# A change to a kernel

A Trainium2 kernel in raw Bass. Each change is traced through the code before it is run; then its result is given, and at the end why.

## The inputs

The reference program's inputs, by name, type and shape:

~~~text
x: float32 [8, 1024, 128]
adj: float32 [1024, 1024]
L0_gnn_W1: float32 [256, 128]
L0_gnn_b1: float32 [256]
L0_gnn_g1: float32 [256]
L0_gnn_be1: float32 [256]
L0_gnn_W2: float32 [128, 256]
L0_gnn_b2: float32 [128]
L0_gnn_g2: float32 [128]
L0_gnn_be2: float32 [128]
L1_gnn_W: float32 [128, 128]
L1_gnn_b_lin: float32 [128]
L1_gnn_b: float32 [128]
L2_gnn_W1: float32 [128, 128]
L2_gnn_b1: float32 [128]
L2_gnn_W2: float32 [128, 128]
L2_gnn_b2: float32 [128]
L3_gnn_W: float32 [128, 128]
L3_gnn_a: float32 [256, 1]
~~~

## The kernel

This version passes the check below. Parts that the changes do not touch are left out, as marked.

~~~python
from contextlib import ExitStack, contextmanager
import concourse.bass as bass
from concourse import mybir
ALU = mybir.AluOpType
ACT = mybir.ActivationFunctionType
F32 = mybir.dt.float32
BF16 = mybir.dt.bfloat16
AX_X = mybir.AxisListType.X
P = 128
N = 1024
NT = N // P
RETIRED = []
# ... lines 13 to 29 left out
def build_constants(nc, S):
    with semaphore(nc, "filled") as filled, semaphore(nc, "selected") as selected, nc.Block() as block:
        @block.gpsimd
        def _(pool):
            nc.gpsimd.memset(S["ident"][:, :], 0.0).then_inc(filled, 1)
            nc.gpsimd.memset(S["ones"][:, :], 1.0).then_inc(filled, 1)
# ... lines 36 to 39 left out
            nc.gpsimd.tensor_copy(S["ident16"][:, :], S["ident"][:, :]).then_inc(filled, 1)
# ... lines 41 to 47 left out
def build_laplacian(nc, S, gcn=False):
    A, L, ident = S["adj"], S["L"], S["ident"]
    with ExitStack() as ctx:
        tag = "g" if gcn else "l"
        sem = lambda n: ctx.enter_context(semaphore(nc, tag + n))
        turned = [ctx.enter_context(nc.psum_tensor(f"{tag}lap_turned{k}", [P, 2, 512], F32)) for k in range(2)]
        drow = ctx.enter_context(nc.psum_tensor(tag + "lap_drow", [P, 2, 512], F32))
        st = ctx.enter_context(nc.sbuf_tensor(tag + "lap_stat", [P, 12, NT], F32))
        junk = ctx.enter_context(nc.sbuf_tensor(tag + "lap_junk", [P, N], F32))
        dg = ctx.enter_context(nc.sbuf_tensor(tag + "lap_diag", [P, NT, P], F32))
        rows, cols, diag, deg, root, rinv, tmp, half, pos, dd = (st[:, i, :] for i in range(10))
        tr_done, tr_copied, summed, deg_ready, root_ready, dg_ready, row_ready = map(
# ... lines 60 to 73 left out
                last = nc.tensor.matmul(drow[:, t // 4, (t % 4) * P:(t % 4) * P + P], S["ones"][:, :], dg[:, t, :],
                                        start=True, stop=True)
            last.then_inc(row_ready, 1)
        @block.scalar
        def _(act):
            for t in range(NT):
                act.wait_ge(tr_done, t + 1)
                nc.scalar.activation(L[:, t, :], turned[t % 2][:, :, :].rearrange("p a c -> p (a c)"), ACT.Copy).then_inc(tr_copied, 1)
            act.wait_ge(deg_ready, 1)
            nc.scalar.activation(root, deg, ACT.Sqrt).then_inc(root_ready, 1)
        @block.vector
        def _(dve):
# ... lines 86 to 91 left out
            for t in range(NT):
                link(nc.vector.tensor_tensor_reduce(out=junk[:, 0:P], in0=A[:, t, t * P:(t + 1) * P], in1=ident[:, :], scale=1.0,
                                                    scalar=0.0, op0=ALU.mult, op1=ALU.add, accum_out=diag[:, t:t + 1]))
            dve.wait_ge(tr_copied, NT)
            link(nc.vector.reduce_sum(cols, L[:, :, :], axis=AX_X))
            link(nc.vector.tensor_tensor(tmp, rows, cols, ALU.add))
            link(nc.vector.tensor_tensor(S["deg"][:, :], tmp, diag, ALU.subtract))
# ... lines 99 to 102 left out
            dve.wait_ge(root_ready, 1)
            link(nc.vector.reciprocal(rinv, root))
            link(nc.vector.tensor_tensor(tmp, deg, rinv, ALU.mult))
            link(nc.vector.tensor_tensor(tmp, tmp, root, ALU.add))
            link(nc.vector.tensor_scalar(tmp, tmp, 0.5, None, ALU.mult))
            link(nc.vector.reciprocal(rinv, tmp))
            link(nc.vector.tensor_tensor(rinv, rinv, pos, ALU.mult))
            link(nc.vector.tensor_scalar(half, rinv, 1.0 if gcn else -0.5, None, ALU.mult))
            for t in range(NT):
                nc.vector.tensor_scalar(dg[:, t, :], ident[:, :], rinv[:, t:t + 1], None, ALU.mult).then_inc(dg_ready, 1)
            link(nc.vector.tensor_tensor(dd, rinv, rinv, ALU.mult))
            link(nc.vector.tensor_tensor(dd, dd, S["deg"][:, :], ALU.mult))
            link(nc.vector.tensor_scalar(dd, dd, -1.0, None, ALU.add))
            dve.wait_ge(row_ready, 1)
            for t in range(NT):
                if gcn:
                    own = L[:, t, t * P:(t + 1) * P]
                    link(nc.vector.tensor_tensor(own, own, ident[:, :], ALU.add))
                else:
                    link(nc.vector.tensor_tensor(L[:, t, :], L[:, t, :], A[:, t, :], ALU.add))
                link(nc.vector.scalar_tensor_tensor(out=L[:, t, :], in0=L[:, t, :], scalar=half[:, t:t + 1],
                                                    in1=drow[:, :, :].rearrange("p a c -> p (a c)"), op0=ALU.mult, op1=ALU.mult))
                if gcn:
                    continue
# ... lines 127 to 133 stand in the diff
    with ExitStack() as ctx:
# ... lines 135 to 156 stand in the diff
        bodies = [(0, 0, 1, 1, NB_P), (0, 1, LP - 1, 0, NB_P)] + [(b, 0, LP, 0, NB_P) for b in range(1, NT - 1)] \
            + [(NT - 1, 0, LP - 1, 0, NB_P), (NT - 1, LP - 1, 1, 0, NB_P - 1)]
        last_body = len(bodies) - 1
# ... lines 160 to 190 stand in the diff
                    pn = it + panels_before[k]
                    pe.wait_ge(window_ready, pn + 1)
# ... lines 193 to 220 stand in the diff
                            pe.wait_ge(turned_copied, pn * 2 + 2)
                        if i >= 4:
                            pe.wait_ge(updated, it * per_chunks[k] + (before(per_chunks, k) + i - 2))
# ... lines 224 to 239 stand in the diff
                    pn = it + panels_before[k]
                    r0 = it * NB_P + it0 * NB_P
                    i0 = it * NB_P + (b * P + it0 * NB_P)
# ... lines 243 to 260 stand in the diff
                        act.wait_ge(turned, pn * 2 + 1)
                        for h in range((T + 3) // 4):
                            w = min(4, T - 4 * h) * P
                            last = nc.scalar.activation(PTa[:, (b + 4 * h) * P:(b + 4 * h) * P + w], ring[h][:, 0:w], ACT.Copy)
                        last.then_inc(turned_copied, 1)
# ... lines 266 to 283 stand in the diff
                with dve.Fori(0, cnt) as it:
                    pn = it + panels_before[k]
                    k0 = [0]
                    base = before(per_links, k)
                    def mark(ins):
                        k0[0] += 1
                        ins.then_inc(chain, 1)
                        return k0[0]
                    def after(m):
                        dve.wait_ge(chain, it * per_links[k] + (base + m))
# ... lines 294 to 371 stand in the diff
                    dve.wait_ge(turned, pn * 2 + 2)
                    for h in range((T + 3) // 4):
                        w = min(4, T - 4 * h) * P
                        last = V_.tensor_copy(PTb[:, (b + 4 * h) * P:(b + 4 * h) * P + w], ring[2 + h][:, 0:w])
                    last.then_inc(turned_copied, 1)
                    for i, (m, c0, w) in enumerate(chunks(b)):
                        dve.wait_ge(prod_ready, it * per_chunks[k] + (before(per_chunks, k) + i + 1))
                        a = A[:, b + m, b * P + c0:b * P + c0 + w]
                        V_.tensor_tensor(a, a, ring[i % 4][:, 0:w], ALU.add).then_inc(updated, 1)
                    dve.wait_ge(saved, pn * 4 + 5)
            b = NT - 1
            total_rows = before(per_rows, len(bodies))
            L_ = NB_P - 1
# ... lines 385 to 402 stand in the diff
EPS = 1e-5
NB = 8
D = 128
GR = NB * NT
def flat(ap):
    return ap.rearrange("p a c -> p (a c)")
def norm_relu(nc, S, tag):
    x, h = S["x"], S["h"]
    with ExitStack() as ctx:
        sem = lambda n: ctx.enter_context(semaphore(nc, f"ln{tag}_" + n))
        sb = lambda n, s: ctx.enter_context(nc.sbuf_tensor(f"ln{tag}_" + n, s, F32))
        tot = sb("tot", [P, GR]); mean = sb("mean", [P, GR]); ss = sb("ss", [P, GR]); var = sb("var", [P, GR])
        root = sb("root", [P, GR]); inv = sb("inv", [P, GR]); sq = sb("sq", [P, 2, NT, D])
        chain, centred, squared, summed, var_ready, root_ready = map(
            sem, ("chain", "centred", "squared", "summed", "var_ready", "root_ready"))
        block = ctx.enter_context(nc.Block())
        bc = lambda a, k=D: a.unsqueeze(2).broadcast_to([P, a.shape[1], k])
        @block.scalar
        def _(act):
            for b in range(NB):
                act.wait_ge(centred, b + 1)
                if b >= 2:
# ... lines 425 to 427 left out
            nc.scalar.activation(root[:, :], var[:, :], ACT.Sqrt).then_inc(root_ready, 1)
        @block.vector
        def _(dve):
# ... lines 431 to 436 left out
            link(V.reduce_sum(tot[:, :], x[:, :, :], axis=AX_X))
# ... lines 438 to 441 left out
            for b in range(NB):
                g = slice(b * NT, (b + 1) * NT)
                V.tensor_tensor(h[:, g, :], x[:, g, :], bc(mean[:, g]), ALU.subtract).then_inc(centred, 1)
# ... lines 445 to 449 left out
            dve.wait_ge(root_ready, 1)
# ... lines 451 to 455 left out
            for b in range(NB):
                g = slice(b * NT, (b + 1) * NT)
                V.scalar_tensor_tensor(out=h[:, g, :], in0=h[:, g, :], scalar=0.0, in1=bc(inv[:, g]), op0=ALU.max, op1=ALU.mult).then_inc(chain, 1)
# ... lines 459 to 473 left out
def gcn_layer(nc, S, prm):
    x, h, aT = S["x"], S["h"], S["aT"]
    F2, CH, NC = 2, 512, 2 * NB
    with ExitStack() as ctx:
        sem = lambda n: ctx.enter_context(semaphore(nc, "gcn_" + n))
        sb = lambda n, s: ctx.enter_context(nc.sbuf_tensor("gcn_" + n, s, F32))
# ... lines 480 to 483 left out
        inv = sb("inv", [P, F2]); sc = sb("sc", [P, F2]); bi = sb("bi", [P, F2])
# ... lines 485 to 502 left out
        def _(pool):
            pool.sem_inc(agg_done, 2)
            with pool.Fori(0, NB) as b:
                pool.wait_ge(agg_done, 2 * b + 2)
                nc.gpsimd.tensor_copy(hb[:, :, :], h[:, bass.ds(b * NT, NT), :]).then_inc(hb_ready, 1)
        @block.tensor
        def _(pe):
            pe.wait_ge(loaded, 176)
            for f in range(F2):
                nc.tensor.transpose(psT[0][:, f, :], w1[:, f, :], S["ident"][:, :]).then_inc(w_turned, 1)
                nc.tensor.transpose(psT[0][:, 2 + f, :], w2[:, f * P:(f + 1) * P], S["ident"][:, :]).then_inc(w_turned, 1)
            pe.wait_ge(w_ready, 2)
# ... lines 515 to 538 left out
                    last = nc.tensor.transpose(psT[i % 2][:, s, :], z[:, 0, i * CH + s * P:i * CH + (s + 1) * P], S["ident"][:, :])
                last.then_inc(t_done, 1)
        def evac(act, i):
            act.wait_ge(o_done, i + 1)
            nc.scalar.activation(z[:, 0, i * CH:(i + 1) * CH], psZ[i % 4][:, :], ACT.Identity, bias=vec2[:, 0, 0:1]).then_inc(o_copied, 1)
        @block.scalar
        def _(act):
# ... lines 546 to 548 left out
            with act.Fori(0, NB) as b:
                for c in range(2):
                    act.wait_ge(agg_done, 2 * b + (c + 3))
                    act.wait_ge(z_done, 4 * b + (2 * c + 2))
                    nc.scalar.activation(ag[:, c, :], psA[c][:, :], ACT.Copy).then_inc(agg_copied, 1)
                for c in range(2):
                    for f in range(F2):
                        act.wait_ge(z_done, 4 * b + (2 * c + f + 5))
                        nc.scalar.activation(z[:, f, bass.ds(b * N + c * CH, CH)], psZ[2 * c + f][:, :], ACT.Identity,
                                             bias=vec[:, 0, f:f + 1]).then_inc(z_copied, 1)
            act.wait_ge(var_ready, 1)
            nc.scalar.activation(root[:, :], var[:, :], ACT.Sqrt).then_inc(root_ready, 1)
            act.wait_ge(aff_ready, 2)
            for i in range(NC):
                for f in range(F2):
                    zc = z[:, f, i * CH:(i + 1) * CH]
                    nc.scalar.activation(zc, zc, ACT.Relu, bias=bi[:, f:f + 1], scale=sc[:, f:f + 1]).then_inc(relu_done, 1)
# ... lines 566 to 618 left out
def attention_layer(nc, S, prm, dot):
    x, h, adj, ident = S["x"], S["h"], S["adj"], S["ident"]
    tag = "dot_" if dot else "gat_"
    T = NT
    with ExitStack() as ctx:
        sem = lambda n: ctx.enter_context(semaphore(nc, tag + n))
        sb = lambda n, s: ctx.enter_context(nc.sbuf_tensor(tag + n, s, F32))
        ps = lambda n, s: ctx.enter_context(nc.psum_tensor(tag + n, s, F32))
# ... lines 627 to 629 left out
        tiny = sb("tiny", [P, 1]); mx = sb("mx", [P, NT]); nm = sb("nm", [P, NT]); sm = sb("sm", [P, NT]); ri = sb("ri", [P, NT]); s1 = sb("s1", [P, NT]); s2 = sb("s2", [P, N])
# ... lines 631 to 657 left out
        def _(pe):
# ... lines 659 to 661 left out
            with pe.Fori(0, NB) as b:
# ... lines 663 to 681 left out
                def turn(t):
                    pe.wait_ge(ex_ready, b * T + (t + 1))
                    for k in range(2):
                        if t:
                            pe.wait_ge(p_copied, b * (2 * T) + (2 * t - 1 + k))
                        for u in range(4):
                            last = nc.tensor.transpose(psP[k][:, u * P:(u + 1) * P], pr[:, t % 2, (4 * k + u) * P:(4 * k + u + 1) * P], ident[:, :])
                        last.then_inc(p_turned, 1)
# ... lines 690 to 747 left out
        def _(dve):
# ... lines 749 to 753 left out
                V.tensor_scalar(rep[:, :], S["ones"][:, :], cols[:, 1:2], None, ALU.mult).then_inc(rep_ready, 1)
# ... lines 755 to 757 left out
            with dve.Fori(0, NB) as b:
# ... lines 759 to 771 left out
                def process(t):
# ... lines 773 to 782 left out
                    else:
# ... lines 784 to 788 left out
                        V.tensor_tensor_reduce(out=st, in0=m[:, :], in1=adj[:, t, :], scale=1.0, scalar=-3e38, op0=ALU.add, op1=ALU.max,
                                               accum_out=mx[:, t:t + 1]).then_inc(z_read, 1)
# ... lines 791 to 807 left out
def spectral_layer(nc, S, prm):
    x, h, U, UT = S["x"], S["h"], S["U"], S["UT"]
    with ExitStack() as ctx:
        sem = lambda n: ctx.enter_context(semaphore(nc, "spec_" + n))
        sb = lambda n, s: ctx.enter_context(nc.sbuf_tensor("spec_" + n, s, F32))
        ps = lambda n, s: ctx.enter_context(nc.psum_tensor("spec_" + n, s, F32))
# ... lines 814 to 899 left out
                    last = nc.tensor.transpose(pst[t % 4][:, s // 4, (s % 4) * P:(s % 4 + 1) * P], src[:, s, t * P:(t + 1) * P], S["ident"][:, :])
# ... lines 901 to 911 left out
def back_transform(nc, S):
    V_, U = S["V"], S["U"]
    with ExitStack() as ctx:
        sem = lambda n: ctx.enter_context(semaphore(nc, "bt_" + n))
        sb = lambda n, s: ctx.enter_context(nc.sbuf_tensor("bt_" + n, s, F32))
# ... lines 917 to 922 left out
        ident = S["ident"]
# ... lines 924 to 1026 left out
PTS = 7
GRP = 8
KEEP = 1e-20
def eigenvalues(nc, S):
    dB, eB, nep, ne2p, lam, ident = S["dB"], S["eB"], S["nep"], S["ne2p"], S["lam"], S["ident"]
    HP = P // 2
    M = N // 2
    B = 2 * NT
    W = B * PTS
    NG = M // GRP
    with ExitStack() as ctx:
        sem = lambda n: ctx.enter_context(semaphore(nc, "ev_" + n))
        sb = lambda n, s, d=F32: ctx.enter_context(nc.sbuf_tensor("ev_" + n, s, d))
# ... lines 1040 to 1050 left out
        chain, tables, sgn_done, sgn_free, counted, cleared, swapped, middle_ready, signs_ready, folded, halves_counted = map(
# ... lines 1052 to 1191 left out
def eigenvectors(nc, S):
    dB, nep, ne2p, lam, Y = S["dB"], S["nep"], S["ne2p"], S["lam"], S["Y"]
    with ExitStack() as ctx:
        sem = lambda n: ctx.enter_context(semaphore(nc, "vec_" + n))
        sb = lambda n, s, d=F32: ctx.enter_context(nc.sbuf_tensor("vec_" + n, s, d))
# ... lines 1197 to 1199 left out
        UN = 32
        fixed = lambda i: f[:, i * UN * NT:(i + 1) * UN * NT].rearrange("p (s t) -> p s t", t=NT)
        dF, dT, pF, pT = (fixed(i) for i in range(4)); eF = sb("eF", [P, UN]); eT = sb("eT", [P, UN])
        chain, norm_ready, root_ready = map(sem, ("chain", "norm_ready", "root_ready"))
        sg = sb("sign", [P, 10, NT]); eS = sb("eS", [P, 64]); thr = sb("thr", [P, 64]);
# ... lines 1205 to 1213 left out
        def _(dve):
# ... lines 1215 to 1223 left out
            for rnd in range(2):
# ... lines 1225 to 1227 left out
                with dve.Fori(0, N // UN) as it:
                    i0 = it * UN
                    j0 = it * (-UN) + (N - UN)
# ... lines 1231 to 1236 left out
                    rows = lambda arr, i: arr[:, :, bass.ds(i, UN)].rearrange("p t s -> p s t")
# ... lines 1238 to 1340 left out
            s_, lv, tm = sg[:, 1, :], sg[:, 2, :], sg[:, 3, :]
# ... lines 1342 to 1359 left out
def program(nc, x, adj, prm, out):
    RETIRED.clear()
    with ExitStack() as ctx:
        sb = lambda n, s, d=F32: ctx.enter_context(nc.sbuf_tensor(n, s, d))
        mat = lambda n, k=N: nc.sbuf_tensor(n, [P, NT, k], F32)
        S = {"ident": sb("ident", [P, P]), "ident16": sb("ident16", [P, P], BF16), "ones": sb("ones", [P, P]), "deg": sb("deg", [P, NT]),
             "x": sb("x", [P, GR, D])}
# ... lines 1367 to 1440 left out
~~~

## The check

Each version is built for the chip and then run in the instruction-level simulator with its race detector on. The run must end, and the outputs must be finite and agree with the reference within bounds. A version can fail by a data race, a semaphore race, a deadlock, NaN or inf, wrong values, a read of memory that it has not written, or a refusal by the build. The simulator fills memory that was never written with NaN and refuses most reads of bytes that still belong to an earlier tile.

## Change 1, to the kernel above

~~~diff
--- before.py
+++ after.py
@@ -127,7 +127,8 @@
                 link(nc.vector.scalar_tensor_tensor(out=L[:, t, t * P:(t + 1) * P], in0=ident[:, :], scalar=dd[:, t:t + 1],
                                                     in1=L[:, t, t * P:(t + 1) * P], op0=ALU.mult, op1=ALU.add))
 NB_P = 16
-PADC = 144
+PADC = 64
+XC = N + 49
 def tridiagonalise(nc, S):
     A, V, ident, ones = S["L"], S["V"], S["ident"], S["ones"]
     dB, eB, hinv = S["dB"], S["eB"], S["hinv"]
@@ -135,22 +136,27 @@
         sem = lambda n: ctx.enter_context(semaphore(nc, "tri_" + n))
         sb = lambda n, s, d=F32: ctx.enter_context(nc.sbuf_tensor("tri_" + n, s, d))
         ps = lambda n, s: ctx.enter_context(nc.psum_tensor("tri_" + n, s, F32))
-        x = sb("x", [P, NT]); xm = sb("xm", [P, NT]); x2 = sb("x2", [P, NT]); x3 = sb("x3", [P, NT]); x4 = sb("x4", [P, NT])
-        vh = sb("vh", [P, NT]); vm = sb("vm", [P, NT]); g0 = sb("g0", [P, NT]); Bn = sb("Bn", [P, NT]); fB = sb("fB", [P, NT])
-        rowsum = sb("rowsum", [P, NT]); corr = sb("corr", [P, NT]); t1 = sb("t1", [P, NT]); z = sb("z", [P, NT]); q0 = sb("q0", [P, NT]); q = sb("q", [P, NT])
-        part = sb("part", [P, 2]); kp = sb("kp", [P, 2]); tt = sb("tt", [P, 2]); mu = sb("mu", [P, 1]); tiny = sb("tiny", [P, 1])
-        sc = sb("sc", [P, 16]); pair = sb("pair", [P, 2]); inv = sb("inv", [P, 2])
+        xm = sb("xm", [P, NT]); vm = sb("vm", [P, NT]); x2 = sb("x2", [P, NT]); x3 = sb("x3", [P, NT])
+        gx = sb("gx", [P, NT]); Bn = sb("Bn", [P, NT]); fB = sb("fB", [P, NT])
+        rowsum = sb("rowsum", [P, NT]); corr = sb("corr", [P, NT]); t1 = sb("t1", [P, NT]); z = sb("z", [P, NT]); q = sb("q", [P, NT])
+        q0S = sb("q0S", [P, NB_P, NT]); part = sb("part", [P, 1]); kp = sb("kp", [P, 1]); mu = sb("mu", [P, 1]); tiny = sb("tiny", [P, 1])
+        sg = sb("sg", [P, 1]); rt = sb("rt", [P, 1]); S2 = sb("S2", [P, 1]); fl = sb("fl", [P, NB_P]); s4 = sb("s4", [P, NB_P])
+        pair = sb("pair", [P, NB_P, 2]); inv = sb("inv", [P, 2])
         prodb = sb("prodb", [P, NT * 32]); prodc = sb("prodc", [P, NT * 32]); tr = sb("tr", [P, NT * 32])
-        Cw = sb("Cw", [P, NT, NB_P]); Hw = sb("Hw", [P, NB_P, NT]); Mw = sb("Mw", [P, NB_P, NT])
-        neS = sb("neS", [P, NB_P]); tauS = sb("tauS", [P, NB_P]); dS = sb("dS", [P, NB_P]); DS = sb("DS", [P, N])
-        low = sb("low", [P, P])
+        Cw = sb("Cw", [P, NT, NB_P]); Hw = sb("Hw", [P, NB_P, NT]); Mw = sb("Mw", [P, NB_P, NT]); hot2 = sb("hot2", [P, NB_P]); half_M = sb("half_M", [P, NB_P, NT])
+        eS = sb("eS", [P, NB_P]); tauS = sb("tauS", [P, NB_P]); dS = sb("dS", [P, NB_P]); DS = sb("DS", [P, N])
+        low = sb("low", [P, P]); half = sb("half", [P, P])
         PTa, PTb = (S["Y"][:, k, :] for k in range(2))
         ybank = ps("y", [P, 512]); rbank = ps("r", [P, 512]); kbank = ps("k", [P, 512])
         ring = [ps(f"ring{k}", [P, 512]) for k in range(4)]
-        y = ybank[:, 0:(NT + 1) * 32]; tot = kbank[:, 0:2]; kc = kbank[:, 32:34]
-        names = ("x_ready", "parts_ready", "tot_ready", "root_ready", "rows_ready", "mv_ready", "kc_parts", "kc_ready", "panel_done", "saved",
+        y = ybank[:, 0:NT * 32]; coefs = ybank[:, 288:320]; rows = rbank[:, 0:32]; sigma = rbank[:, 64:65]
+        pivot = lambda s: rbank[:, 128 + 2 * s:130 + 2 * s]
+        kc = lambda s: kbank[:, 2 * s:2 * s + 2]
+        names = ("x_ready", "norm_part", "norm_ready", "pivot_ready", "root_ready", "rows_ready", "coefs_ready", "mv_ready", "xm_ready", "inv_ready", "vm_ready",
+                 "v_ready", "w_ready", "kappa_part", "kappa_ready", "z_ready", "c_ready", "scalars_ready", "saved",
                  "window_ready", "turned", "turned_copied", "prod_ready", "updated", "chain", "start_ready", "low_ready", "last_ready")
-        (x_ready, parts_ready, tot_ready, root_ready, rows_ready, mv_ready, kc_parts, kc_ready, panel_done, saved,
+        (x_ready, norm_part, norm_ready, pivot_ready, root_ready, rows_ready, coefs_ready, mv_ready, xm_ready, inv_ready, vm_ready,
+         v_ready, w_ready, kappa_part, kappa_ready, z_ready, c_ready, scalars_ready, saved,
          window_ready, turned, turned_copied, prod_ready, updated, chain, start_ready, low_ready, last_ready) = (sem(n) for n in names)
         block = ctx.enter_context(nc.Block())
         LP = P // NB_P
@@ -160,31 +166,46 @@
         def chunks(b):
             T = NT - b
             return [(m, c0, min(512, T * P - c0)) for m in range(T) for c0 in range(0, T * P, 512)]
-        per_links = [sum(22 + 4 * (s > 0) for s in range(bd[3], bd[4])) for bd in bodies]
+        per_links = [sum(11 + 6 * (s > 0) for s in range(bd[3], bd[4])) + 1 for bd in bodies]
         per_rows = [sum(s > 0 for s in range(bd[3], bd[4])) for bd in bodies]
         per_steps = [bd[4] - bd[3] for bd in bodies]
         per_chunks = [len(chunks(bd[0])) if k != last_body else 0 for k, bd in enumerate(bodies)]
         count = [bd[2] for bd in bodies]
         before = lambda per, k: sum(per[i] * count[i] for i in range(k))
         panels_before = [sum(count[:k]) for k in range(len(bodies))]
-        def head(bank, k):
-            return bank[:, 0:2 * NB_P].rearrange("p (f s) -> p f s", f=2)
-        def panel(b, r):
-            return A[:, b:NT, N + r * 32:N + r * 32 + 32].rearrange("p t (f s) -> p t f s", f=2)
-        def swapped(b):
-            return A[:, b:NT, N + 16:N + 48].rearrange("p t (f s) -> p t f s", f=2)
+        xcol = lambda b: A[:, b:NT, XC:XC + 1].rearrange("p t o -> p (t o)")
+        vcol = lambda b, s: A[:, b:NT, N + s:N + s + 1].rearrange("p t o -> p (t o)")
+        wcol = lambda b, s: A[:, b:NT, N + 16 + s:N + 17 + s].rearrange("p t o -> p (t o)")
+        v_w = lambda b: A[:, b:NT, N:N + 32].rearrange("p t (f s) -> p t f s", f=2)
         @block.gpsimd
         def _(pool):
             nc.gpsimd.memset(low[:, :], 1.0).then_inc(low_ready, 1)
             nc.gpsimd.memset(Mw[:, :, :], 1.0).then_inc(low_ready, 1)
+            nc.gpsimd.memset(half_M[:, :, :], 0.5).then_inc(low_ready, 1)
             nc.gpsimd.memset(Hw[:, :, :], 0.0).then_inc(low_ready, 1)
+            nc.gpsimd.memset(half[:, :], 0.5).then_inc(low_ready, 1)
             nc.gpsimd.memset(A[:, :, N:N + PADC], 0.0).then_inc(low_ready, 1)
-            pool.wait_ge(low_ready, 4)
+            pool.wait_ge(low_ready, 6)
             nc.gpsimd.affine_select(out=low[:, :], in_=low[:, :], compare_op=ALU.is_gt, fill=0.0, base=0,
                                     pattern=[[-1, P]], channel_multiplier=1).then_inc(low_ready, 1)
+            for k, (b, it0, cnt, s0, s1) in enumerate(bodies):
+                T = NT - b
+                with pool.Fori(0, cnt) as it:
+                    pool.wait_ge(window_ready, it + (panels_before[k] + 1))
+                    for s in range(s0, s1):
+                        n = it * per_steps[k] + (before(per_steps, k) + s - s0)
+                        pool.wait_ge(x_ready, n + 1)
+                        nc.gpsimd.tensor_tensor(xm[:, b:NT], xcol(b), Mw[:, s, 0:T], ALU.mult).then_inc(xm_ready, 1)
+                        pool.wait_ge(vm_ready, n + 1)
+                        nc.gpsimd.tensor_tensor(A[:, b:NT, N + s:N + s + 33:32], vm[:, b:NT].unsqueeze(2).broadcast_to([P, T, 2]),
+                                                Hw[:, s, 0:T].unsqueeze(2).broadcast_to([P, T, 2]), ALU.add).then_inc(v_ready, 1)
         @block.tensor
         def _(pe):
-            pe.wait_ge(low_ready, 5)
+            def four(out, lhsT, rhs, start=True, stop=True, pending=False):
+                for g in range(4):
+                    last = nc.tensor.matmul(out[32 * g:32 * g + 32, :], lhsT(g), rhs, start=start, stop=stop, skip_group_check=pending)
+                return last
+            pe.wait_ge(low_ready, 7)
             for k, (b, it0, cnt, s0, s1) in enumerate(bodies):
                 T = NT - b
                 with pe.Fori(0, cnt) as it:
@@ -193,28 +214,44 @@
                     pe.wait_ge(updated, it * per_chunks[k] + (before(per_chunks, k) + 1))
                     for s in range(s0, s1):
                         n = it * per_steps[k] + (before(per_steps, k) + s - s0)
-                        hot = Hw[:, s, 0:1].broadcast_to([P, P])
-                        pe.wait_ge(x_ready, n + 1)
-                        for t in range(T):
+                        hot = lambda g: Hw[:, s, 0:1].broadcast_to([P, 32])
+                        def product(t):
                             for g in range(4):
-                                cols = A[:, b + t, b * P:N + P].rearrange("p (c m) -> p c m", m=P)[:, 0:T + (s > 0), 32 * g:32 * g + 32]
-                                last = nc.tensor.matmul(y[32 * g:32 * g + 32, 0:(T + (s > 0)) * 32], x[:, b + t:b + t + 1].broadcast_to([P, 32]), cols,
+                                cols = A[:, b + t, b * P:N].rearrange("p (c m) -> p c m", m=P)[:, :, 32 * g:32 * g + 32]
+                                last = nc.tensor.matmul(y[32 * g:32 * g + 32, 0:T * 32], A[:, b + t, XC:XC + 1].broadcast_to([P, 32]), cols,
                                                         start=(t == 0), stop=(t == T - 1))
                             if t == T - 1:
                                 last.then_inc(mv_ready, 1)
-                            if t == 0:
-                                pe.wait_ge(parts_ready, n + 1)
-                                nc.tensor.matmul(tot, ones[:, :], part[:, :], start=True, stop=True).then_inc(tot_ready, 1)
-                                if s:
-                                    nc.tensor.matmul(head(rbank, k), hot, panel(b, 0)[:, 0, :, :], start=True, stop=True).then_inc(rows_ready, 1)
-                        pe.wait_ge(kc_parts, n + 1)
-                        nc.tensor.matmul(kc, ones[:, :], kp[:, :], start=True, stop=True).then_inc(kc_ready, 1)
+                        pe.wait_ge(x_ready, n + 1)
+                        four(pivot(s), hot, A[:, b, XC - 1:XC + 1]).then_inc(pivot_ready, 1)
+                        early = 0 if T < 4 else 2
+                        for t in range(early):
+                            product(t)
+                        pe.wait_ge(norm_part, n + 1)
+                        four(sigma, lambda g: ones[:, 0:32], part[:, :]).then_inc(norm_ready, 1)
+                        if T < 4:
+                            for t in range(T):
+                                product(t)
+                        if s:
+                            pe.wait_ge(w_ready, n + 1)
+                            four(rows, hot, A[:, b, N + 16:N + 48]).then_inc(rows_ready, 1)
+                            for t in range(T):
+                                last = four(coefs, lambda g: A[:, b + t, XC:XC + 1].broadcast_to([P, 32]), A[:, b + t, N + 16:N + 48], start=(t == 0), stop=(t == T - 1))
+                            last.then_inc(coefs_ready, 1)
+                        if T >= 4:
+                            for t in range(early, T):
+                                product(t)
+                        pe.wait_ge(kappa_part, n + 1)
+                        four(kc(s), lambda g: half[:, 0:32], kp[:, 0:1].broadcast_to([P, 2])).then_inc(kappa_ready, 1)
+                        pe.wait_ge(z_ready, n + 1)
+                        four(kc(s)[:, 1:2], lambda g: hot2[:, s:s + 1].broadcast_to([P, 32]), z[:, b:b + 1], start=False, pending=True).then_inc(c_ready, 1)
                     if k == last_body:
                         continue
-                    pe.wait_ge(x_ready, it * per_steps[k] + (before(per_steps, k) + per_steps[k] + 1))
+                    pe.wait_ge(w_ready, it * per_steps[k] + (before(per_steps, k) + per_steps[k] + 1))
                     for f in range(2):
                         for t in range(T):
-                            last = nc.tensor.transpose(ring[2 * f + t // 4][:, (t % 4) * P:(t % 4) * P + P], A[:, b + t, N + 16 * f:N + 16 * f + P], ident[:, :])
+                            four_copies = A[:, b + t, N + 16 * f:N + 16 * f + 32].unsqueeze(1).broadcast_to([P, 4, 32])
+                            last = nc.tensor.transpose(ring[2 * f + t // 4][:, (t % 4) * P:(t % 4) * P + P], four_copies, ident[:, :])
                         last.then_inc(turned, 1)
                     for i, (m, c0, w) in enumerate(chunks(b)):
                         if i < 4:
@@ -224,16 +261,17 @@
                         g = 32 * (i % 4)
                         nc.tensor.matmul(ring[i % 4][:, 0:w], PTa[g:g + 32, (b + m) * P:(b + m + 1) * P], PTb[g:g + 32, b * P + c0:b * P + c0 + w],
                                          start=True, stop=True).then_inc(prod_ready, 1)
+            pe.wait_ge(w_ready, N - 1)
             pe.wait_ge(x_ready, N - 1)
-            nc.tensor.matmul(head(rbank, 0), Hw[:, NB_P - 1, 0:1].broadcast_to([P, P]), panel(NT - 1, 0)[:, 0, :, :], start=True, stop=True).then_inc(rows_ready, 1)
+            four(rows, lambda g: Hw[:, NB_P - 1, 0:1].broadcast_to([P, 32]), A[:, NT - 1, N + 16:N + 48]).then_inc(rows_ready, 1)
             pe.wait_ge(last_ready, 4)
-            nc.tensor.matmul(tot, ones[:, :], part[:, :], start=True, stop=True).then_inc(tot_ready, 1)
+            four(sigma, lambda g: ones[:, 0:32], part[:, :]).then_inc(norm_ready, 1)
             for c in range(2):
                 last = nc.tensor.matmul(ring[c][:, :], ones[:, :], DS[:, c * 512:(c + 1) * 512], start=True, stop=True)
-            last.then_inc(tot_ready, 1)
+            last.then_inc(norm_ready, 1)
         @block.scalar
         def _(act):
-            act.wait_ge(low_ready, 5)
+            act.wait_ge(low_ready, 7)
             for k, (b, it0, cnt, s0, s1) in enumerate(bodies):
                 T = NT - b
                 with act.Fori(0, cnt) as it:
@@ -243,18 +281,23 @@
                     act.wait_ge(updated, it * per_chunks[k] + (before(per_chunks, k) + 1))
                     act.wait_ge(saved, pn * 4 + 1)
                     nc.scalar.activation(Hw[:, :, 0], ident[:, bass.ds(r0, NB_P)], ACT.Copy)
+                    nc.scalar.activation(hot2[:, :], ident[:, bass.ds(r0, NB_P)], ACT.Copy, scale=0.5)
                     nc.scalar.activation(Mw[:, :, 0], low[:, bass.ds(r0, NB_P)], ACT.Copy)
+                    nc.scalar.activation(half_M[:, :, 0], low[:, bass.ds(r0, NB_P)], ACT.Copy, scale=0.5)
                     nc.scalar.activation(Cw[:, b:NT, :], A[:, b:NT, bass.ds(i0, NB_P)], ACT.Copy).then_inc(window_ready, 1)
                     for s in range(s0, s1):
                         n = it * per_steps[k] + (before(per_steps, k) + s - s0)
-                        act.wait_ge(tot_ready, n + 1)
-                        nc.scalar.activation(tt[:, :], tot, ACT.Copy).then_inc(root_ready, 1)
-                        nc.scalar.activation(mu[:, :], tot[:, 0:1], ACT.Sqrt, bias=tiny[:, :]).then_inc(root_ready, 1)
-                    act.wait_ge(panel_done, pn + 1)
+                        act.wait_ge(norm_ready, n + 1)
+                        nc.scalar.activation(mu[:, :], sigma, ACT.Sqrt, bias=tiny[:, :]).then_inc(root_ready, 1)
+                        act.wait_ge(xm_ready, n + 1)
+                        act.wait_ge(inv_ready, n + 1)
+                        nc.scalar.activation(vm[:, b:NT], xm[:, b:NT], ACT.Copy, scale=inv[:, 1:2]).then_inc(vm_ready, 1)
+                    act.wait_ge(w_ready, it * per_steps[k] + (before(per_steps, k) + per_steps[k] + 1))
+                    act.wait_ge(scalars_ready, pn * 3 + 3)
                     W = s1 - s0
                     j0 = i0 + (s0 - 1)
                     nc.scalar.activation(V[:, b:NT, bass.ds(j0, W)], A[:, b:NT, N + s0:N + s1], ACT.Copy).then_inc(saved, 1)
-                    nc.scalar.activation(eB[:, bass.ds(j0, W)], neS[:, s0:s1], ACT.Copy, scale=-1.0).then_inc(saved, 1)
+                    nc.scalar.activation(eB[:, bass.ds(j0, W)], eS[:, s0:s1], ACT.Copy, scale=2.0).then_inc(saved, 1)
                     nc.scalar.activation(hinv[:, bass.ds(j0, W)], tauS[:, s0:s1], ACT.Copy).then_inc(saved, 1)
                     nc.scalar.activation(DS[:, bass.ds(i0 + s0, W)], dS[:, s0:s1], ACT.Copy).then_inc(saved, 1)
                     if k != last_body:
@@ -266,18 +309,19 @@
         @block.vector
         def _(dve):
             V_ = nc.vector
-            dve.wait_ge(low_ready, 5)
+            dve.wait_ge(low_ready, 7)
             V_.memset(tiny[:, :], 1e-30).then_inc(start_ready, 1)
             V_.memset(DS[:, :], 0.0).then_inc(start_ready, 1)
             V_.memset(eB[:, :], 0.0).then_inc(updated, 1)
             V_.memset(hinv[:, :], 0.0).then_inc(saved, 1)
+            V_.memset(z[:, :], 0.0).then_inc(w_ready, 1)
             dve.wait_ge(start_ready, 2)
             V_.tensor_copy(DS[:, 0:1], A[:, 0, 0:1]).then_inc(start_ready, 1)
-            V_.tensor_copy(x[:, :], A[:, :, 0:1].rearrange("p t o -> p (t o)")).then_inc(start_ready, 1)
+            V_.tensor_scalar(xcol(0), A[:, :, 0:1].rearrange("p t o -> p (t o)"), 0.5, None, ALU.mult).then_inc(start_ready, 1)
             dve.wait_ge(start_ready, 4)
             dve.wait_ge(updated, 1)
             dve.wait_ge(saved, 1)
-            V_.tensor_tensor(x[:, 0:1], x[:, 0:1], low[:, 0:1], ALU.mult).then_inc(x_ready, 1)
+            V_.tensor_tensor(A[:, 0, XC:XC + 1], A[:, 0, XC:XC + 1], low[:, 0:1], ALU.mult).then_inc(x_ready, 1)
             for k, (b, it0, cnt, s0, s1) in enumerate(bodies):
                 T = NT - b
                 act_t = slice(b, NT)
@@ -294,78 +338,84 @@
                     for s in range(s0, s1):
                         n = it * per_steps[k] + (before(per_steps, k) + s - s0)
                         nrow = it * per_rows[k] + (before(per_rows, k) + s - max(s0, 1))
-                        X = x[:, act_t]; M_ = Mw[:, s, 0:T]; H_ = Hw[:, s, 0:T]
+                        X = xcol(b); H_ = Hw[:, s, 0:T]; q0 = q0S[:, s, 0:T]
                         c3 = lambda a: a[:, b * 32:b * 32 + T * 2 * s].rearrange("p (t f s) -> p t f s", f=2, s=s)
+                        spread = lambda a: a.rearrange("p (f s) -> p f s", f=2)[:, :, 0:s].unsqueeze(1).broadcast_to([P, T, 2, s])
+                        trc = tr[:, 0:T * 32].rearrange("p (t m) -> p t m", m=32)[:, :, 0]
+                        tm = t1[:, act_t] if s else trc
+                        col = Bn[:, act_t] if s else Cw[:, act_t, 0]
+                        f1 = fl[:, s:s + 1]; c4 = s4[:, s:s + 1]
                         dve.wait_ge(x_ready, n + 1)
                         if s == s0:
                             dve.wait_ge(window_ready, pn + 1)
-                        V_.tensor_tensor_reduce(out=x2[:, act_t], in0=X, in1=X, scale=1.0, scalar=0.0, op0=ALU.mult, op1=ALU.add, accum_out=part[:, 0:1])
-                        V_.tensor_tensor(part[:, 1:2], x[:, b:b + 1], Hw[:, s, 0:1], ALU.mult).then_inc(parts_ready, 1)
-                        k_xm = mark(V_.tensor_tensor(xm[:, act_t], X, M_, ALU.mult))
+                        V_.tensor_tensor_reduce(out=x2[:, act_t], in0=X, in1=X, scale=1.0, scalar=0.0, op0=ALU.mult, op1=ALU.add,
+                                                accum_out=part[:, 0:1]).then_inc(norm_part, 1)
+                        dve.wait_ge(pivot_ready, n + 1)
+                        k_sg = mark(V_.tensor_scalar(sg[:, :], pivot(s)[:, 1:2], 0.0, -0.5, ALU.is_ge, ALU.add))
+                        def turn():
+                            dve.wait_ge(mv_ready, n + 1)
+                            return mark(V_.transpose(tr[:, 0:T * 32], y[:, 0:T * 32]))
+                        if T < 3:
+                            k_t = turn()
+                        dve.wait_ge(norm_ready, n + 1)
+                        k_fl = mark(V_.tensor_scalar(f1, pivot(s)[:, 1:2], pivot(s)[:, 1:2], sigma, ALU.mult, ALU.is_lt))
                         if s:
                             dve.wait_ge(rows_ready, nrow + 1)
-                            kk = mark(V_.tensor_tensor(c3(prodb), swapped(b)[:, :, :, 0:s], head(rbank, k)[:, :, 0:s].unsqueeze(1).broadcast_to([P, T, 2, s]), ALU.mult))
-                            after(kk)
-                            kk = mark(V_.tensor_reduce(rowsum[:, act_t], c3(prodb), mybir.AxisListType.XY, ALU.add))
-                        dve.wait_ge(root_ready, 2 * n + 1)
-                        k_sg = mark(V_.tensor_scalar(sc[:, 0:1], tt[:, 1:2], 0.0, -0.5, ALU.is_ge, ALU.add))
-                        V_.tensor_scalar(sc[:, 1:2], tt[:, 1:2], tt[:, 1:2], tt[:, 0:1], ALU.mult, ALU.is_lt)
+                            k_b = mark(V_.tensor_tensor(c3(prodb), v_w(b)[:, :, :, 0:s], spread(rows), ALU.mult))
+                        dve.wait_ge(root_ready, n + 1)
+                        kk = mark(V_.reciprocal(rt[:, :], mu[:, :]))
                         if s:
-                            after(kk)
-                            k_Bn = mark(V_.tensor_tensor(Bn[:, act_t], Cw[:, act_t, s], rowsum[:, act_t], ALU.add))
-                        else:
-                            k_Bn = mark(V_.tensor_copy(Bn[:, act_t], Cw[:, act_t, s]))
-                        dve.wait_ge(root_ready, 2 * n + 2)
-                        kk = mark(V_.reciprocal(sc[:, 2:3], mu[:, :]))
+                            after(k_b)
+                            k_b = mark(V_.tensor_reduce(rowsum[:, act_t], c3(prodb), mybir.AxisListType.XY, ALU.add))
                         after(kk)
-                        kk = mark(V_.scalar_tensor_tensor(out=sc[:, 3:4], in0=sc[:, 2:3], scalar=tt[:, 0:1], in1=mu[:, :], op0=ALU.mult, op1=ALU.add))
-                        k_fB = mark(V_.tensor_scalar(fB[:, act_t], Bn[:, act_t], sc[:, 1:2], None, ALU.mult))
+                        kk = mark(V_.scalar_tensor_tensor(out=S2[:, :], in0=rt[:, :], scalar=sigma, in1=mu[:, :], op0=ALU.mult, op1=ALU.add))
+                        if s:
+                            dve.wait_ge(coefs_ready, nrow + 1)
+                            k_c = mark(V_.tensor_tensor(c3(prodc), v_w(b)[:, :, :, 0:s], spread(coefs), ALU.mult))
                         after(kk)
-                        V_.tensor_scalar(pair[:, 0:1], sc[:, 3:4], sc[:, 0:1], None, ALU.mult)
-                        kk = mark(V_.tensor_scalar(pair[:, 1:2], sc[:, 3:4], sc[:, 0:1], tt[:, 1:2], ALU.mult, ALU.add))
+                        kk = mark(V_.scalar_tensor_tensor(out=pair[:, s, :], in0=S2[:, :].broadcast_to([P, 2]), scalar=sg[:, :], in1=pivot(s), op0=ALU.mult, op1=ALU.add))
+                        if s:
+                            after(k_b)
+                            k_b = mark(V_.tensor_tensor(Bn[:, act_t], Cw[:, act_t, s], rowsum[:, act_t], ALU.add))
                         after(kk)
-                        kk = mark(V_.reciprocal(inv[:, :], pair[:, :]))
-                        k_ne = mark(V_.tensor_scalar(neS[:, s:s + 1], pair[:, 1:2], sc[:, 1:2], tt[:, 1:2], ALU.mult, ALU.subtract))
+                        kk = mark(V_.reciprocal(inv[:, :], pair[:, s, :]))
+                        k_inv = kk
+                        if s:
+                            after(k_c)
+                            k_c = mark(V_.tensor_reduce(corr[:, act_t], c3(prodc), mybir.AxisListType.XY, ALU.add))
+                            after(k_b)
+                        k_fB = mark(V_.tensor_scalar(fB[:, act_t], col, f1, None, ALU.mult))
+                        after(k_inv)
+                        k_s4 = mark(V_.tensor_scalar(c4, inv[:, 0:1], f1, None, ALU.mult))
+                        V_.scalar_tensor_tensor(out=gx[:, act_t], in0=X, scalar=inv[:, 0:1], in1=H_, op0=ALU.mult, op1=ALU.add).then_inc(inv_ready, 1)
+                        if T >= 3:
+                            k_t = turn()
+                        if s:
+                            after(max(k_t, k_c))
+                            k_t = mark(V_.tensor_tensor(tm, trc, corr[:, act_t], ALU.add))
+                        dve.wait_ge(inv_ready, n + 1)
+                        after(k_t)
+                        V_.scalar_tensor_tensor(out=x3[:, act_t], in0=tm, scalar=c4, in1=gx[:, act_t], op0=ALU.mult, op1=ALU.mult,
+                                                accum_out=kp[:, 0:1]).then_inc(kappa_part, 1)
+                        V_.scalar_tensor_tensor(out=z[:, act_t], in0=tm, scalar=c4, in1=fB[:, act_t], op0=ALU.mult, op1=ALU.add).then_inc(z_ready, 1)
+                        dve.wait_ge(z_ready, n + 1)
+                        kk = mark(V_.tensor_tensor(q0, z[:, act_t], col, ALU.subtract))
                         after(kk)
-                        k_is = mark(V_.tensor_scalar(sc[:, 4:5], inv[:, 0:1], sc[:, 1:2], None, ALU.mult))
-                        k_vh = mark(V_.scalar_tensor_tensor(out=vh[:, act_t], in0=xm[:, act_t], scalar=inv[:, 1:2], in1=H_, op0=ALU.mult, op1=ALU.add))
-                        after(k_is)
-                        k_tau = mark(V_.tensor_scalar(tauS[:, s:s + 1], pair[:, 1:2], sc[:, 4:5], None, ALU.mult))
-                        mark(V_.tensor_scalar(sc[:, 5:6], pair[:, 1:2], sc[:, 4:5], 0.5, ALU.mult, ALU.mult))
-                        mark(V_.tensor_scalar(vm[:, act_t], xm[:, act_t], inv[:, 1:2], None, ALU.mult))
-                        after(k_tau)
-                        k_g0 = mark(V_.scalar_tensor_tensor(out=g0[:, act_t], in0=vh[:, act_t], scalar=tauS[:, s:s + 1], in1=H_, op0=ALU.mult, op1=ALU.subtract))
-                        dve.wait_ge(mv_ready, n + 1)
-                        k_tr = mark(V_.transpose(tr[:, 0:T * 32], y[:, 0:T * 32]))
-                        trc = tr[:, 0:T * 32].rearrange("p (t m) -> p t m", m=32)[:, :, 0]
-                        if s:
-                            coef = y[:, T * 32:T * 32 + 32].rearrange("p (f s) -> p f s", f=2)[:, :, 0:s].unsqueeze(1).broadcast_to([P, T, 2, s])
-                            kk = mark(V_.tensor_tensor(c3(prodc), swapped(b)[:, :, :, 0:s], coef, ALU.mult))
-                            after(kk)
-                            kk = mark(V_.tensor_reduce(corr[:, act_t], c3(prodc), mybir.AxisListType.XY, ALU.add))
-                            after(kk)
-                            kk = mark(V_.tensor_tensor(t1[:, act_t], trc, corr[:, act_t], ALU.add))
-                        else:
-                            after(k_tr)
-                            kk = mark(V_.tensor_copy(t1[:, act_t], trc))
+                        kk = mark(V_.tensor_tensor(q[:, act_t], q0, half_M[:, s, 0:T], ALU.mult))
+                        dve.wait_ge(vm_ready, n + 1)
+                        dve.wait_ge(kappa_ready, n + 1)
                         after(kk)
-                        kk = mark(V_.scalar_tensor_tensor(out=z[:, act_t], in0=t1[:, act_t], scalar=sc[:, 4:5], in1=fB[:, act_t], op0=ALU.mult, op1=ALU.add))
-                        after(kk)
-                        V_.tensor_tensor_reduce(out=x3[:, act_t], in0=z[:, act_t], in1=g0[:, act_t], scale=1.0, scalar=0.0, op0=ALU.mult, op1=ALU.add, accum_out=kp[:, 0:1])
-                        V_.scalar_tensor_tensor(out=x4[:, act_t], in0=z[:, act_t], scalar=sc[:, 5:6], in1=vh[:, act_t], op0=ALU.mult, op1=ALU.mult,
-                                                accum_out=kp[:, 1:2]).then_inc(kc_parts, 1)
-                        k_q = mark(V_.tensor_tensor(q0[:, act_t], Bn[:, act_t], z[:, act_t], ALU.subtract))
-                        mark(V_.tensor_copy(A[:, act_t, N + s:N + s + 129:32], vh[:, act_t].unsqueeze(2).broadcast_to([P, T, 5])))
-                        after(k_q)
-                        k_q = mark(V_.tensor_tensor(q[:, act_t], q0[:, act_t], M_, ALU.mult))
-                        dve.wait_ge(kc_ready, n + 1)
-                        mark(V_.scalar_tensor_tensor(out=A[:, act_t, N + 16 + s:N + 16 + s + 97:32], in0=vh[:, act_t].unsqueeze(2).broadcast_to([P, T, 4]), scalar=kc[:, 1:2],
-                                                in1=z[:, act_t].unsqueeze(2).broadcast_to([P, T, 4]), op0=ALU.mult, op1=ALU.subtract))
-                        after(k_q)
-                        V_.scalar_tensor_tensor(out=x[:, act_t], in0=vm[:, act_t], scalar=kc[:, 0:1], in1=q[:, act_t], op0=ALU.mult, op1=ALU.add).then_inc(x_ready, 1)
-                        last = V_.tensor_tensor(dS[:, s:s + 1], q0[:, b:b + 1], kc[:, 0:1], ALU.add)
-                        if s == s1 - 1:
-                            last.then_inc(panel_done, 1)
+                        V_.scalar_tensor_tensor(out=X, in0=vm[:, act_t], scalar=kc(s)[:, 0:1], in1=q[:, act_t], op0=ALU.mult, op1=ALU.subtract).then_inc(x_ready, 1)
+                        dve.wait_ge(v_ready, n + 1)
+                        dve.wait_ge(c_ready, n + 1)
+                        V_.scalar_tensor_tensor(out=wcol(b, s), in0=vcol(b, s), scalar=kc(s)[:, 1:2], in1=z[:, act_t], op0=ALU.mult, op1=ALU.subtract).then_inc(w_ready, 1)
+                    kappas = kbank[:, 2 * s0:2 * s1].rearrange("p (s o) -> p s o", o=2)[:, :, 0]
+                    pivots = rbank[:, 128 + 2 * s0:128 + 2 * s1].rearrange("p (s o) -> p s o", o=2)[:, :, 1]
+                    kk = mark(V_.tensor_tensor(eS[:, s0:s1], pair[:, s0:s1, 1], fl[:, s0:s1], ALU.mult))
+                    V_.tensor_tensor(tauS[:, s0:s1], pair[:, s0:s1, 1], s4[:, s0:s1], ALU.mult).then_inc(scalars_ready, 1)
+                    V_.scalar_tensor_tensor(out=dS[:, s0:s1], in0=kappas, scalar=2.0, in1=q0S[:, s0:s1, 0], op0=ALU.mult, op1=ALU.subtract).then_inc(scalars_ready, 1)
+                    after(kk)
+                    V_.tensor_tensor(eS[:, s0:s1], pivots, eS[:, s0:s1], ALU.subtract).then_inc(scalars_ready, 1)
                     assert k0[0] == per_links[k], (k0, per_links[k])
                     if k == last_body:
                         continue
@@ -385,18 +435,19 @@
             c3 = prodb[:, 0:2 * L_].rearrange("p (f s) -> p f s", f=2)
             dve.wait_ge(rows_ready, total_rows + 1)
             dve.wait_ge(x_ready, N - 1)
+            dve.wait_ge(w_ready, N - 1)
             dve.wait_ge(saved, 4 * sum(count) + 1)
-            V_.tensor_tensor(c3, swapped(b)[:, 0, :, 0:L_], head(rbank, 0)[:, :, 0:L_], ALU.mult).then_inc(last_ready, 1)
+            V_.tensor_tensor(c3, v_w(b)[:, 0, :, 0:L_], rows.rearrange("p (f s) -> p f s", f=2)[:, :, 0:L_], ALU.mult).then_inc(last_ready, 1)
             dve.wait_ge(last_ready, 1)
             V_.tensor_reduce(rowsum[:, b:NT], c3, mybir.AxisListType.XY, ALU.add).then_inc(last_ready, 1)
             dve.wait_ge(last_ready, 2)
             V_.tensor_tensor(DS[:, N - 1:N], Cw[:, b, NB_P - 1:NB_P], rowsum[:, b:NT], ALU.add).then_inc(last_ready, 1)
-            V_.tensor_tensor(part[:, 0:1], x[:, b:NT], ident[:, P - 1:P], ALU.mult)
+            V_.scalar_tensor_tensor(out=part[:, 0:1], in0=A[:, b, XC:XC + 1], scalar=2.0, in1=ident[:, P - 1:P], op0=ALU.mult, op1=ALU.mult)
             dve.wait_ge(last_ready, 3)
             V_.tensor_tensor(DS[:, :].rearrange("p (t m) -> p t m", m=P), DS[:, :].rearrange("p (t m) -> p t m", m=P), ident[:, :].unsqueeze(1).broadcast_to([P, NT, P]),
                              ALU.mult).then_inc(last_ready, 1)
-            dve.wait_ge(tot_ready, N - 2 + 2)
-            V_.tensor_copy(eB[:, N - 2:N - 1], tot[:, 0:1]).then_inc(last_ready, 1)
+            dve.wait_ge(norm_ready, N - 2 + 2)
+            V_.tensor_copy(eB[:, N - 2:N - 1], sigma).then_inc(last_ready, 1)
             V_.tensor_copy(dB[:, 0:512], ring[0][:, :]).then_inc(last_ready, 1)
             V_.tensor_copy(dB[:, 512:N], ring[1][:, :]).then_inc(last_ready, 1)
             dve.wait_ge(last_ready, 7)
~~~

### Trace

1. Hunks in order.
- Constants: `PADC` goes from 144 to 64; new `XC = N + 49`.
- Tiles: the x vector moves to column `XC` of `A`. New or reshaped tiles include `gx`, `q0S`, `fl`, `s4`, `pair[P,16,2]`, `hot2`, `half_M` and `half`.
- PSUM: `y = ybank[:, 0:NT*32]`, `coefs = ybank[:, 288:320]`. In `rbank`: `rows` 0:32, `sigma` 64:65, `pivot(s)` 128+2s. In `kbank`: `kc(s)`.
- Semaphores are renamed and added; `per_links` changes.
- Pool: memsets, then `xm` and the v column of each step.
- PE: `four`, early products, coefficients, kappa and c matmuls, transposes through `four_copies`.
- ACT: `hot2`, `half_M`, `mu`, `vm`, saves.
- DVE: start-up, steps, panel scalars, last row.

2. Columns. The memset covers N..N+63. v is stored at `N + s:N + s + 33:32`, so at N+s and N+32+s; w is at N+16+s. `rows` reads N+16..N+47, x is N+49, and `pivot` reads N+48 (zero) and N+49. The second transpose reads N+16..N+47. The highest column is 49, inside 64. Every pad byte is written before `low_ready` reaches 7.

3. Pool start-up. Six memsets precede `pool.wait_ge(low_ready, 6)`, and `affine_select` makes 7. PE, ACT and DVE all wait for 7, so these counts agree.

4. Step totals. The bodies give 15 + 62*16 + 15 = 1022 steps. `x_ready` starts at 1 and ends at 1023 = N-1. `w_ready` starts at 1 from the z memset and also ends at N-1. In step n=0 (s=1) PE needs `w_ready` 1, which holds. In a middle step it needs n+1, supplied by step n-1. `norm_ready` ends at 1022+2, matching `N - 2 + 2`. `last_ready` still reaches 4 and then 7.

5. `per_links`. With s=0 the marks are sg, turn, fl, reciprocal, S2, pair, inv, fB, s4, q0 and q, which is 11. With s>0 there are also prodb, rowsum, prodc, Bn, corr and tm, giving 17. The panel adds one for `eS`. The formula `11 + 6*(s>0)`, plus 1, agrees.

6. Does halving x preserve the algebra? sigma is |x|²/4 and mu is |x|/2, so S2 = |x|. `pair` holds ±|x|/2 and (x_p±|x|)/2. `vm` is a ratio and is unchanged. `c4*tm` doubles one factor and halves the other. `gx` is tau*v, so summing y*gx gives tau*v·z - z_p by symmetry of A. `half` yields half of that for the next X; `hot2` adds z_p/2 for w. `eS` carries `scale=2.0`, and dS uses `scalar=2.0`. The formula holds.

7. Can X be overwritten too early? Its readers are pivot (`pivot_ready`), products (`mv_ready`), coefficients (`coefs_ready`), Pool's xm (through `xm_ready`, then `vm_ready`), and DVE's own norm sum (through `norm_part`, then `norm_ready`) and `gx` (`inv_ready`). DVE waits for all of these before `out=X`. No hazard there.

8. With T<3 and s=0, `after(k_t)` covers only an early mark, yet c4 and fB are read next. `dve.wait_ge(inv_ready, n + 1)` is raised by the later `gx` instruction on the strict FIFO queue and covers both.

9. kc accumulation. The kappa matmul writes both columns with start=True. The c matmul adds to column 1 with start=False, and no other start touches `kbank` between them. The bits are set, so the sum forms.

10. Now the y accumulation, for the first step: body 0, s=1, T=8, `early = 2`. PE issues `product(0)` with start=True and `product(1)` with start=False, both into `ybank[..., 0:256]`. The group is open, since stop comes only at t=7. After sigma and rows PE runs `last = four(coefs, ..., start=(t == 0), ...)`. `coefs` is `ybank[:, 288:320]`: the allocation is `[P, 512]` F32, exactly one 2 KiB bank. Are columns 288:320 in a separate clearing region? The Trainium skill's page on PSUM states that a first matmul clears the written bits over the whole 2 KiB bank on the quadrants it writes, not just over its own columns. `four` starts once in each of the four quadrants, so all bits of y clear while its data stays.

11. PE then runs `for t in range(early, T): product(t)`. `product(2)` has start=False and finds clear bits in columns 0:256, so it overwrites tiles 0 and 1's sum. Products 3..7 add to that. y becomes the sum over t=2..7 only. DVE transposes it after `mv_ready`, and it enters tm, kappa, z and w. Matmuls on PE complete in program order, so no schedule avoids this. It recurs at every s>0 step with T>=4 (b=0..4). With T<4 all products finish before coefs, and with s=0 there is no coefs matmul; there the sum accumulated in y is correct.

12. The old code had the coefficients as an extra block of the same y matmul, one start for both. The new split lacks that. `skip_group_check` is `pending`, False for coefs. Whether the builder objects to such a start is not shown by the lines.

13. Same-bank overlaps. After `norm_ready`, ACT reads `sigma` in `rbank` while PE may write `rows` there. DVE reads `kc(s)[:, 0:1]` while PE may write `kc(s)[:, 1:2]`. No wait orders either pair. The bytes are disjoint, but the skill's page on PSUM makes a collision a matter of bank and quadrant. This is a real hazard whose occurrence depends on timing.

14. `four_copies` is `[P, 4, 32]` with a zero step. It supplies 128 elements for a 128-column output, and the groups of 32 rows then carry (v,w) against (w,v). What `transpose` asserts about such an operand is not printed.

15. Weighing. The cleared bits of y are certain from the first step. The damaged product gives finite but wrong reflectors and updates, hence a false tridiagonal form and wrong spectral outputs. The bank overlaps are possible and could be reported earlier as a race; a group check could also refuse the start. The forecast is wrong values, from `coefs` starting inside y's open group.

Verdict before the run: it gives wrong values (chance of passing: 22 in 100).

### Result

The version was refused by the build.

~~~text
AssertionError: matmul: the stationary operand (lhsT) lowers to [[8704, 128], [0, 4], [1, 32]], which must be a [K, M] pattern with exactly one free dimension (got 3 dims including the partition dim); slice or rearrange lhsT so its free dims merge (the compiler back end: "RHS AP can only have one free dimension")
  line 1489, in kernel: program(nc, args["x"], args["adj"], args, out)
  line 1451, in program: tridiagonalise(nc, S)
  line 202, in tridiagonalise: @block.tensor
  line 254, in _: last = nc.tensor.transpose(ring[2 * f + t // 4][:, (t % 4) * P:(t % 4) * P + P], four_copies, ident[:, :])
~~~

## Trying a fix

The message refuses the stationary operand of the `transpose` in `tridiagonalise`: partition dim `[8704, 128]`, then two free dims, `[0, 4]` and `[1, 32]`. They come from `four_copies`, which takes 32 columns and does `unsqueeze(1).broadcast_to([P, 4, 32])`. A step of 0 times 4 and a step of 1 times 32 cannot merge. The old line passed 128 adjacent columns, which the narrower `PADC` no longer holds. One repair is to supply four copies of (v, w) on 32-row groups from 32 stored columns. `four` does so with a plain 32-column stationary operand against `ident`, keeping the narrow padding. The same patch mends the fault of steps 10 and 11: `coefs` moves to `kbank`, where no group is open when its start comes.

~~~diff
--- before.py
+++ after.py
@@ -150,5 +150,5 @@
         ybank = ps("y", [P, 512]); rbank = ps("r", [P, 512]); kbank = ps("k", [P, 512])
         ring = [ps(f"ring{k}", [P, 512]) for k in range(4)]
-        y = ybank[:, 0:NT * 32]; coefs = ybank[:, 288:320]; rows = rbank[:, 0:32]; sigma = rbank[:, 64:65]
+        y = ybank[:, 0:NT * 32]; coefs = kbank[:, 288:320]; rows = rbank[:, 0:32]; sigma = rbank[:, 64:65]
         pivot = lambda s: rbank[:, 128 + 2 * s:130 + 2 * s]
         kc = lambda s: kbank[:, 2 * s:2 * s + 2]
@@ -251,6 +251,5 @@
                     for f in range(2):
                         for t in range(T):
-                            four_copies = A[:, b + t, N + 16 * f:N + 16 * f + 32].unsqueeze(1).broadcast_to([P, 4, 32])
-                            last = nc.tensor.transpose(ring[2 * f + t // 4][:, (t % 4) * P:(t % 4) * P + P], four_copies, ident[:, :])
+                            last = four(ring[2 * f + t // 4][:, (t % 4) * P:(t % 4) * P + P], lambda g: A[:, b + t, N + 16 * f:N + 16 * f + 32], ident[:, :])
                         last.then_inc(turned, 1)
                     for i, (m, c0, w) in enumerate(chunks(b)):
~~~

Each stationary operand now has one free dim of 32, and the product with `ident` gives the wanted rows. `turned` still rises once per `f`. In `kbank` the `coefs` start follows `w_ready`, so the last kc pair is finished, and the next kappa start sets fresh bits before the c matmul adds. The new risks are a later refusal that the first one hid, and the same-bank overlaps of step 13, which stay. They weigh moderately against a pass. Chance of passing: 66 in 100.

The patched version failed with a data race.

~~~text
PsumBankConflict: PSUM bank conflict (core 0): DVE READ(tri_r) and the earlier PE WRITE(tri_r) both use PSUM bank 1, partitions 0-31, and nothing orders them: the earlier instruction is PE instruction #1713 and engine DVE is only synchronized with PE instructions through #1704. Two engines may not access one 2048-byte PSUM bank within the same 32-partition quadrant at the same time, reads included and whether or not their bytes overlap (here partitions 0-31 on PE and 0-127 on DVE): the bank is one single-ported RAM per partition and the hardware does not arbitrate. On trn2 the NEFF runs to completion and NRT reports TRAINIUM_NC_ERROR_TYPE_PSUM_COLLISION (NRT_EXEC_COMPLETED_WITH_ERR, code 1004), a colliding read can return corrupted data and a colliding Activation or DVE write is mostly dropped; measured for every pairing of a PE write, an Activation read or write and a DVE read or write in one block, clean across quadrants and across banks. Order the two with a semaphore wait, or put them on different banks. (neuron-cc's scheduler fences such pairs, in a pass concourse does not run; 
~~~

### A second try, on top of the first

The refusal is gone; the overlap of step 13, which the first patch left, now shows. DVE is synchronized through PE #1704. Counting forward, eight early product matmuls follow the pivot, so #1713 is the first `sigma` matmul, on partitions 0-31. `sg` reads `pivot(s)` in `tri_r`, bank 1, while PE writes `sigma` there. The change put `pivot`, `sigma` and `rows` in one bank. The message also rules out two simultaneous readers, so ACT's `mu` conflicts with DVE's `fl`. A repair needs separate banks or waits. `ring` is idle during the steps: `sigma` takes `ring[2]` and `rows` takes `ring[3]`. `fl` waits for `root_ready`, and X waits for `c_ready` before it reads `kc(s)`. The message is cut after "does not run".

~~~diff
--- before.py
+++ after.py
@@ -150,5 +150,5 @@
         ybank = ps("y", [P, 512]); rbank = ps("r", [P, 512]); kbank = ps("k", [P, 512])
         ring = [ps(f"ring{k}", [P, 512]) for k in range(4)]
-        y = ybank[:, 0:NT * 32]; coefs = kbank[:, 288:320]; rows = rbank[:, 0:32]; sigma = rbank[:, 64:65]
+        y = ybank[:, 0:NT * 32]; coefs = kbank[:, 288:320]; rows = ring[3][:, 0:32]; sigma = ring[2][:, 64:65]
         pivot = lambda s: rbank[:, 128 + 2 * s:130 + 2 * s]
         kc = lambda s: kbank[:, 2 * s:2 * s + 2]
@@ -358,4 +358,5 @@
                             k_t = turn()
                         dve.wait_ge(norm_ready, n + 1)
+                        dve.wait_ge(root_ready, n + 1)
                         k_fl = mark(V_.tensor_scalar(f1, pivot(s)[:, 1:2], pivot(s)[:, 1:2], sigma, ALU.mult, ALU.is_lt))
                         if s:
@@ -404,8 +405,8 @@
                         dve.wait_ge(vm_ready, n + 1)
                         dve.wait_ge(kappa_ready, n + 1)
+                        dve.wait_ge(c_ready, n + 1)
                         after(kk)
                         V_.scalar_tensor_tensor(out=X, in0=vm[:, act_t], scalar=kc(s)[:, 0:1], in1=q[:, act_t], op0=ALU.mult, op1=ALU.subtract).then_inc(x_ready, 1)
                         dve.wait_ge(v_ready, n + 1)
-                        dve.wait_ge(c_ready, n + 1)
                         V_.scalar_tensor_tensor(out=wcol(b, s), in0=vcol(b, s), scalar=kc(s)[:, 1:2], in1=z[:, act_t], op0=ALU.mult, op1=ALU.subtract).then_inc(w_ready, 1)
                     kappas = kbank[:, 2 * s0:2 * s1].rearrange("p (s o) -> p s o", o=2)[:, :, 0]
~~~

PE now writes no bank that DVE or ACT may be reading within a step. Transposes into `ring` wait for `w_ready`, after the last reads of `sigma` and `rows`, and the next panel's steps wait for `updated`. The added waits rest on `norm_part` and `z_ready`, raised earlier, so no cycle forms. The panel-end reads keep `rbank` and `kbank` to DVE until that same wait. What remains is a fault in left-out lines or in the numbers, which tempers a likely pass. Chance of passing: 77 in 100.

The patched version passed the check.

The pass confirms both repairs together, for the check; the patched version was not run on a chip. The patch cures the fault. No run tested alone the `coefs` move or either added wait. "the overlap of step 13" is false: that step pairs ACT's `sigma` read with `rows`, and `kc(s)`, not the `pivot` read with `sigma`. X gives up its overlap with the c matmul; a bank of its own for that sum would keep it.

## Why change 1 failed

The rule that decides the first failure is stated by the message: lhsT is [K, M] with exactly one free dimension. In the passing kernel the plain slice `A[:, b + t, N + 16 * f:N + 16 * f + P]` kept it, as v and w lay in repeated copies.

The second rule is in the next message and in the Trainium skill's page on PSUM: no two engines at once in one bank and quadrant, reads included. The passing kernel kept it by one matmul into `tot` in `kbank`, which only ACT read in a step. ACT copied it to `tt`, and DVE used the copy. `rows` stood apart in `rbank`. The change removed `tt`, let DVE read these values directly in PSUM, and split `tot` into `pivot` and `sigma`. `pivot_ready` then orders DVE after the first of those writes but leaves the second free to run beside the read.

On a chip. The build refuses this version, so no program exists and nothing reaches a chip.

The trace in hindsight. Step 14 stopped short. It counted that the operand "supplies 128 elements for a 128-column output" and closed by saying that what `transpose` asserts is not printed. An element count does not settle a pattern's shape. Every stationary operand of the passing kernel that is printed has one free dimension, including the broadcast columns `[P, 32]` and `[P, P]`. That made `four_copies` the new kind of operand to question.

Step 13 had the right rule but an incomplete list. It left out DVE's read of `pivot(s)` for `sg` beside PE's write of `sigma`, the pair that the first patched run stopped at. It also left out the two reads of `sigma` by ACT and DVE, and DVE's reads for `fl` beside PE's write of `rows`. Listing every reader and writer of `rbank` would have found them all.

Step 15 ranked wrong values above a refusal by the build, although the build comes first, and above a reported overlap.

Steps 10 and 11 follow from the PSUM page, but their wrong values were not run: both tries already had `coefs` in `kbank`, apart from y. The patched version also lacks the overlaps of step 13: `sigma` is in `ring[2]` and `rows` in `ring[3]`, and X waits for `c_ready` before it reads `kc(s)`.

To carry over. When a change gives a stationary matmul or transpose operand a new access pattern, such as a broadcast in place of stored copies, write out its [step, count] pairs and check that the free dimensions merge into one; a matching element count is not enough. When a change packs results into one PSUM bank or lets another engine read it, list every engine's reads and writes of that bank and find the waits that order each pair of two different engines on the same quadrant.
